# A change to a kernel

A Trainium2 kernel in raw Bass. Each change is traced through the code before it is run; then its result is given, and at the end why.

## The inputs

The reference program's inputs, by name, type and shape:

~~~text
L0_attn_X: float32 [1, 2048, 128]
L0_attn_Wq: float32 [128, 1024]
L0_attn_bq: float32 [1024]
L0_attn_Wk: float32 [128, 1024]
L0_attn_Wv: float32 [128, 1024]
L0_attn_Wproj: float32 [1024, 128]
L0_attn_bproj: float32 [128]
L0_attn_Wr: float32 [128, 160]
L0_attn_br: float32 [160]
L0_attn_b_nd: float32 [10, 128]
L0_ffn_W_router: float32 [128, 8]
L0_ffn_W_gate: float32 [8, 128, 256]
L0_ffn_b_gate: float32 [8, 256]
L0_ffn_W_up: float32 [8, 128, 256]
L0_ffn_b_up: float32 [8, 256]
L0_ffn_W_out: float32 [8, 256, 128]
L0_ffn_b_out: float32 [8, 128]
~~~

## The kernel

This version passes the check below. Parts that the changes do not touch are left out, as marked.

~~~python
from contextlib import ExitStack
import concourse.bass as bass
from concourse import mybir
ALU = mybir.AluOpType
ACT = mybir.ActivationFunctionType
F32 = mybir.dt.float32
F32R = mybir.dt.float32r
U32 = mybir.dt.uint32
I32 = mybir.dt.int32
X = mybir.AxisListType.X
PE_ONLY = [mybir.EngineType.PE]
P = 128
T, D = 2048, 128
GT = 512
NGROUP = T // GT
NBLK = GT // P
NB_ALL = T // P
E, M = 8, 256
H, DQ, NB = 16, 64, 10
NR = 4 * NB
STACK = ((0, 0, NR), (NR, 0, 64 - NR), (64, 0, NR), (64 + NR, 64 - NR, NR))
NPAIR = H // 2
NQ = 4 * NBLK
NP = 2 * NQ
NH = 4 * NQ
NQK = 16
NV = 8
V_SIDE = (0, 1, 1, 0, 0, 1, 1, 0)
LAG = 2
NEG = -1.0e9
EPS = 1.0e-5
SEGS = ((0, 4, 0), (4, 12, 1), (0, 8, 1), (8, 4, 0), (12, 4, 2))
NSEG = len(SEGS)
BUF_TILES = (15, 31, 15)
NT = [2 * nb + 7 for _, nb, _ in SEGS]
T0 = [sum(NT[:r]) for r in range(NSEG)]
NTILE = sum(NT)
MAXT, MAXB = max(NT), max(nb for _, nb, _ in SEGS)
PAIRS = [(r, i, min(2, NT[r] - i)) for r in range(NSEG) for i in range(0, NT[r], 2)]
P0 = [PAIRS.index((r, 0, 2)) for r in range(NSEG)] + [len(PAIRS)]
RUN1, RUN2 = (0, P0[2]), (P0[2], P0[5])
WS = 1536
FOLD_BANK = (4, 0, 1, 2, 6, 3, 4, 0)
RT = 15
# ... lines 45 to 53 stand in the diff
    extra = []
    o = route_step(g)
    if s in R_STEPS and g + 1 < NGROUP:
        extra.append(("rs", g + 1, R_STEPS.index(s)))
    if s >= NQ and g + 1 < NGROUP:
        extra.append(("e", g + 1, s - NQ))
    if s == X_STEP and g + 1 < NGROUP:
        extra.append(("t", g + 1))
    if s in Z_STEPS:
        extra.append(("z", g, Z_STEPS.index(s)))
    if s == o + 3 and g >= 1:
        extra.append(("x", 3 + g))
    if s == o + 4 and g >= 1:
        extra.append(("r", 3 + g))
    if s == o + 8 and g >= 2:
        extra.append(("p", g))
    return extra
def late(g, s):
    return s < 2 or (s >= 1 and bool(step_uses(g, s - 1)))
USES = [("p", 0), ("p", 1), ("bias",), ("t", 0)]
USES += [("e", 0, q) for q in range(4)]
for _g in range(NGROUP):
    for _s in range(NQ + LAG):
        if _s + 4 < NQ:
# ... lines 78 to 85 stand in the diff
USE = {u: i for i, u in enumerate(USES)}
NORMS = ["x0", "x1", "x2", "x3", "t0", "t1", "x4", "t2", "x5", "t3", "x6", "x7"]
NORM = {u: i for i, u in enumerate(NORMS)}
def stacked_heads(c0, c1):
    found = [(h, max(c0 - NB * h, 0), min(c1 - NB * h, NB)) for h in range(4)]
    return [(h, n0, n1) for h, n0, n1 in found if n0 < n1]
def v_count(j):
    return V_SIDE[:j + 1].count(V_SIDE[j])
def side_of(i):
    return i % 4 // 2
def tiles_before(m):
    return T0[PAIRS[m][0]] + PAIRS[m][1] if m < len(PAIRS) else NTILE
def stored_before(m, slot):
    return len([k for k in range(m) if k % 2 == slot])
def z_count(g, b):
    return 4 * g + b + 1
def macaron(nc, x_in, wq, bq, wk, wv, wproj, bproj, wr, br, brev, wrt, wg, bg, wu, bu, wo, bo, out):
    with ExitStack() as ctx:
        def sb(name, shape, dt=F32):
            return ctx.enter_context(nc.sbuf_tensor(name, shape, dt))
        def sem(name):
            return ctx.enter_context(nc.semaphore(name))
        skew = nc.dram_tensor("skew", (4, 4 * P * 2 * P), F32, kind="Internal").ap()
        brow = nc.dram_tensor("brow", (2, E, 512), F32, kind="Internal").ap()
        xs = [nc.dram_tensor(f"xs{i}", (n * P, D), F32, kind="Internal").ap() for i, n in enumerate(BUF_TILES)]
        ys = [nc.dram_tensor(f"ys{i}", (n * P, D), F32, kind="Internal").ap() for i, n in enumerate(BUF_TILES)]
        bank = [ctx.enter_context(nc.psum_tensor(f"bank{i}", [P, 512], F32)) for i in range(8)]
        acc, misc, ptb = bank[4], bank[5], bank[6:8]
        v_bank = [bank[6], bank[7], acc]
        w_all = sb("w_all", [P, E, WS], F32R)
        w_flat = w_all[:, :, :].rearrange("p e c -> p (e c)")
        b_all = sb("b_all", [P, D], F32R)
# ... lines 118 to 221 left out
        def hi_count(name):
            return order.index(name) + 1
        def lo_count(name):
            return order.index(name) + 1 - (14 if name.startswith("qkv") else 0)
        def pool_count(name):
            return order.index(name) + 1 - 14
# ... lines 228 to 270 left out
        def _(sp):
# ... lines 272 to 380 left out
            for g in range(NGROUP):
# ... lines 382 to 386 left out
                for q in range(4, NQ):
# ... lines 388 to 390 left out
                load_band(g, NQ - 1)
# ... lines 392 to 407 left out
        def _(pool):
# ... lines 409 to 428 left out
                                                 in_=src, in_offset=None).then_inc(scat_late if r == 2 and b >= NBLK else scat[r], 16)
            def scatter_all(r):
                b0, nb, buf = SEGS[r]
                pool.wait_ge(px_link[r], PX_IDX)
                pool.wait_ge(filled[buf], 16)
                for b in range(b0, b0 + nb):
                    scatter(r, b, range(2))
            def scatter_next(i):
                if i == 0:
                    pool.wait_ge(px_link[2], PX_IDX)
                    for q in range(4):
                        pool.wait_ge(xin_full[q], 16 * (RUN1[1] // 4))
                scatter(2, i // 2, (i % 2,))
            def rows_stored(r):
                for i, s in enumerate(ystored):
                    pool.wait_ge(s, 16 * stored_before(P0[r + 1], i))
            def gather_one(r, b, k):
                if r == 0:
                    dst, full = gb[:, b, k, :], ga_full[b]
                elif r == 1:
                    dst, full = gx[:, b % 2, k, :], ga_full[b % NBLK]
                else:
                    dst, full = gb2[:, b, k, :], ga2_full[b]
                nc.gpsimd.indirect_dma_start(out=dst, out_offset=None, in_=ys[SEGS[r][2]],
                                             in_offset=bass.IndirectOffsetOnAxis(ap=idx[:, k, b:b + 1], axis=0)).then_inc(full, 16)
            def gather_next(g, i):
                if i == 0:
                    pool.wait_ge(misc_full, USE["t", g - 1] + 1)
                elif i >= 4 and i % 2 == 0:
                    pool.wait_ge(comb, 4 * g + i // 2 - 1)
                gather_one(1, 4 * g + i // 2, i % 2)
# ... lines 460 to 467 stand in the diff
                        rstd_of(f"t{g + 1}")
                    if p == 2 * o + 2 and g >= 1:
                        rstd_of(f"x{3 + g}")
                    if p == 14 and g + 1 < NGROUP:
                        pool.wait_ge(s_full, g * NQ + 4)
                        nc.gpsimd.tensor_copy(kt[:, :, 0:P], kt[:, :, GT:GT + P]).then_inc(k_carried, 1)
                    if p == 20 and g + 1 < NGROUP:
                        pool.wait_ge(av_full, g * NP + 8)
                        nc.gpsimd.tensor_copy(vt[:, 0, :], vt[:, NBLK, :]).then_inc(v_carried, 1)
                    if p >= 4:
                        pool.wait_ge(pt_full, g * NP + p - 3)
                    pool.wait_ge(rc_ready, g * NP + p + 1)
                    ri = rsum[:, head_col(2 * p, 2)].unsqueeze(2).to_broadcast([P, 2, 256])
                    nc.gpsimd.tensor_tensor(pn_s[p % 4].rearrange("p (h c) -> p h c", h=2),
                                            ex_s[p % 4].rearrange("p (h c) -> p h c", h=2),
                                            ri, ALU.mult).then_inc(pn_ready, 1)
            nc.gpsimd.memset(zero, 0.0).then_inc(zeroed, 1)
            nc.gpsimd.memset(epst[:, :], EPS).then_inc(const_ready, 1)
            nc.gpsimd.memset(mhalf[:, :], -0.5).then_inc(const_ready, 1)
            nc.gpsimd.memset(mone[:, :], -1.0).then_inc(const_ready, 1)
            nc.gpsimd.memset(ident[:, :], 0.0).then_inc(const_ready, 1)
            nc.gpsimd.memset(tri[:, :, :], 1.0).then_inc(const_ready, 1)
            nc.gpsimd.memset(ltri_raw, 1.0).then_inc(const_ready, 1)
            nc.gpsimd.memset(ones[:, :].bitcast(F32), 1.0).then_inc(const_ready, 1)
            nc.gpsimd.memset(fold, 0.0).then_inc(const_ready, 1)
            nc.gpsimd.memset(xn_pro[:, :, P - 1:P], 1.0).then_inc(const_ready, 1)
            nc.gpsimd.memset(mask, 0.0).then_inc(const_ready, 1)
            nc.gpsimd.iota(iota_i, [[1, 32]], base=0, channel_multiplier=0).then_inc(iota_ready, 1)
            nc.gpsimd.iota(part_i, [[1, 1]], base=0, channel_multiplier=1).then_inc(iota_ready, 1)
            pool.wait_ge(const_ready, 10)
            affine(ident[:, :], [[-1, P]], 0, 1, 1.0, ALU.not_equal).then_inc(const_ready, 1)
            affine(fold, [[-1, P]], 0, 1, 1.0, ALU.not_equal).then_inc(const_ready, 1)
            affine(tri[:, :, :], [[1, E], [-1, E]], -1, 0, 0.0, ALU.is_ge).then_inc(const_ready, 1)
            affine(ltri_raw, [[1, P]], -1, -1, 0.0, ALU.is_ge).then_inc(const_ready, 1)
            affine(mask, [[1, P]], -(P - 1), 1, NEG, ALU.is_ge).then_inc(const_ready, 1)
            pool.wait_ge(const_ready, 15)
            affine(fold, [[0, P]], -(P - 1), 1, -1.0, ALU.not_equal).then_inc(const_ready, 1)
            pool.wait_ge(const_ready, 16)
            affine(fold, [[1, P]], -(P - 1), 0, 0.0, ALU.not_equal).then_inc(const_ready, 1)
            for q in range(4):
                rstd_of(f"x{q}")
            nc.gpsimd.memset(raw_bias[:, :], 0.0).then_inc(zeroed, 1)
            nc.gpsimd.memset(raw_r, 0.0).then_inc(zeroed, 1)
            nc.gpsimd.memset(raw_b, 0.0).then_inc(zeroed, 1)
            def split(name):
                pool.wait_ge(split_hi, hi_count(name))
                raw, hi, lo = piece[name]
                nc.gpsimd.tensor_tensor(lo, raw, hi.bitcast(F32), ALU.subtract).then_inc(split_lo_pool, 1)
            scatter_all(0)
            scatter_all(1)
            nc.gpsimd.memset(negs, NEG).then_inc(negs_ready, 1)
            rows_stored(0)
            for i in range(8):
                pool.wait_ge(gu_full, T0[1] + 5 + 2 * i)
                gather_one(0, i // 2, i % 2)
                if i < 6:
                    split(f"qkv{i}")
            pool.wait_ge(split_lo, lo_count("b"))
            pool.wait_ge(s_neg, 64)
            pool.wait_ge(misc_done, USE["bias",] + 1)
            pool.wait_ge(bb_ready, 1)
            nc.gpsimd.memset(kt[:, :, 0:P], 0.0).then_inc(kv_zeroed, 1)
            nc.gpsimd.memset(vt[:, 0, :], 0.0).then_inc(kv_zeroed, 1)
# ... lines 531 to 536 stand in the diff
                pool.wait_ge(xin_full[i], 16 * (RUN1[1] // 4))
            scatter(3, 8, range(2), (T0[2] + 1, 1))
            rstd_of("x7")
            for b in range(9, 12):
                scatter(3, b, range(2), (T0[2] + 3, 1))
            pool.wait_ge(px_link[4], PX_IDX)
            pool.wait_ge(filled[2], 16)
            for b in range(12, 16):
                scatter(4, b, range(2), (T0[2] + 18, 2))
            for r in (2, 3, 4):
                rows_stored(r)
                if r == 2:
                    pool.wait_ge(l_ready, NGROUP * NH)
                for b in range(SEGS[r][0], SEGS[r][0] + SEGS[r][1]):
                    for k in range(2):
                        if r < 4:
                            pool.wait_ge(gu_full, T0[r + 1] + 4 + 2 * (b - SEGS[r][0]) + k)
                        gather_one(r, b, k)
        @block.scalar
        def _(act):
            def split(name, loaded):
                act.wait_ge(*loaded)
                raw, hi, _ = piece[name]
                nc.scalar.activation(hi, raw, ACT.Copy).then_inc(split_hi, 1)
            def normalise(name):
                n = NORM[name]
                k = int(name[1:])
                _, _, _, rstd, _, nmr = norm_bufs(n)
                act.wait_ge(nmr_ready, n + 1)
                if name == "t1":
                    act.wait_ge(misc_full, USE["t", 0] + 1)
                if name == "x6":
# ... lines 569 to 635 left out
            def e_out(g, q):
                if g or q >= 2:
                    act.wait_ge(skew_stored[q % 2], 16 * (8 * g + q // 2))
                act.wait_ge(misc_full, USE["e", g, q] + 1)
                nc.scalar.activation(es[:, q % 2, :], misc[:, :], ACT.Copy).then_inc(misc_done, 1)
            def qk_out(g, i):
                act.wait_ge(qkv_full[0], g * (NQK // 2) + i // 4 * 2 + i % 2 + 1)
                src = bank[i % 4][:, :]
                if i < 8:
                    if i == 0 and g:
                        act.wait_ge(k_carried, g)
                    nc.scalar.activation(kt[:, i, P:], src, ACT.Copy).then_inc(qkv_done[0], 1)
                else:
                    nc.scalar.activation(qt[:, i - 8, :], src, ACT.Identity, scale=0.125,
                                         bias=bias[:, BQ + i - 8:BQ + i - 7]).then_inc(qkv_done[0], 1)
            def r_out(g, q):
                if g:
                    act.wait_ge(misc_full, USE["rs", g, q] + 1)
                else:
                    act.wait_ge(rs_full, q + 1)
                nc.scalar.activation(rs[:, q, :], (misc if g else ptb[q % 2])[:, :], ACT.Identity,
                                     bias=bias[:, BR + q:BR + q + 1]).then_inc(rs_hi, 1)
            def v_out(g, j):
                act.wait_ge(v_full[0], g * (NV // 2) + v_count(j))
                if j == 0 and g:
                    act.wait_ge(v_carried, g)
                c = 512 * (j % 2)
                nc.scalar.activation(vt[:, 1 + j // 2, c:c + 512], v_bank[j % 3][:, :], ACT.Copy).then_inc(v_done[0], 1)
            def qkv_first():
                act.wait_ge(kv_zeroed, 2)
                act.wait_ge(bq_scaled, 1)
                for i in (0, 1):
                    qk_out(0, i)
                r_out(0, 0)
                r_out(0, 1)
                qk_out(0, 4)
                qk_out(0, 5)
                r_out(0, 2)
                r_out(0, 3)
                for i in (8, 9, 12, 13):
# ... lines 676 to 683 stand in the diff
                for s in range(NQ + LAG):
                    if s == X_STEP - 1 and g + 1 < NGROUP:
                        normalise(f"t{g + 1}")
                    if s == X_STEP + 1 and g + 1 < NGROUP:
                        x_hi(g + 1)
                    if s == o + 2 and g >= 1:
                        normalise(f"x{3 + g}")
                    if s == o + 4 and g >= 1:
                        x_route(3 + g)
                    if s < NQ:
                        if s == 0:
                            nc.scalar.activation(warm[:, :], epst[:, 0:1], ACT.Exp)
                            e_out(g, 4)
                            v_out(g, 0)
                        if s + 4 < NQ and not late(g, s):
                            e_out(g, s + 4)
                        for i in range(4):
                            if (s, i) in ((0, 2), (1, 1), (1, 3)):
                                v_out(g, 3 if s == 0 else 4 if i == 1 else 7)
                            n = 4 * s + i
                            if i % 2 == 0 and (n >= 8 or g):
                                act.wait_ge(pn_ready, g * NP + n // 2 - 3)
                            act.wait_ge(l_ready, g * NH + n + 1)
                            nc.scalar.activation(ex_s[n // 2 % 4][:, 256 * (i % 2):256 * (i % 2) + 256], lg_s[i],
                                                 ACT.Exp, bias=nmx[:, head_col(n)], scale=-1.0,
                                                 accum_out=sums[:, head_col(n)]).then_inc(p_ready, 1)
                            if (s == 1 and i == 1) or (s >= 2 and s + 4 < NQ and late(g, s) and i == 0):
                                e_out(g, s + 4)
                    if s == o + 5 and g >= 1:
                        route_exp(1 + g)
# ... lines 714 to 731 stand in the diff
            normalise("x2")
            x_route(1)
            route_exp(0)
            normalise("x3")
            x_route(2)
            x_route(3)
            act.wait_ge(s_bb, 64)
            nc.scalar.activation(bgu_hi, raw_bgu, ACT.Copy).then_inc(bgu_hi_ready, 1)
            for e in range(6):
                split(f"gu{e}", (folded, e + 1))
            route_exp(1)
            for e in range(6, 8):
                split(f"gu{e}", (folded, e + 1))
            for i in range(4):
                split(f"wo{i}", (s_wo, 16))
            nc.scalar.activation(b_all[0:16, :], raw_bo, ACT.Copy).then_inc(bb_hi, 1)
            nc.scalar.activation(warm[:, :], epst[:, 0:1], ACT.Silu)
            xt_hi(0)
            for m in range(RUN1[0], RUN1[1] + 2):
                if m == 15:
                    split("r", (s_wr, 16 * len(STACK)))
                    split("b", (s_brev, 16 * sum(len(stacked_heads(c0, c1)) for _, c0, c1 in STACK)))
                    act.wait_ge(misc_full, USE["bias",] + 1)
                    nc.scalar.activation(bias[:, :], misc[:, 0:NBIAS], ACT.Copy).then_inc(misc_done, 1)
                if 8 <= m < 14:
                    split(f"qkv{m - 8}", (s_qkv[(m - 8) // 2], 16))
                if m == 22:
                    normalise("t0")
                if m == 23:
                    x_hi(0)
                tiles(RUN1, m)
# ... lines 763 to 780 left out
        def _(dve):
# ... lines 782 to 859 left out
            def place(r, links=range(1, PX + 1)):
# ... lines 861 to 960 left out
            def combine(f, b):
                n = NB_ALL * f + b
                if f == 0:
                    rows_ = gb[:, b, :, :] if b < NBLK else gx[:, b % 2, :, :]
                    dve.wait_ge(ga_full[b % NBLK], 32 * (b // NBLK + 1))
                else:
                    rows_ = gb2[:, b, :, :]
                    dve.wait_ge(ga2_full[b], 32)
                v.scalar_tensor_tensor(x[:, b, :], rows_[:, 0, :], wab[:, 0, b:b + 1], x[:, b, :], ALU.mult, ALU.add).then_inc(comb_a, 1)
                dve.wait_ge(comb_a, n + 1)
                v.scalar_tensor_tensor(x[:, b, :], rows_[:, 1, :], wab[:, 1, b:b + 1], x[:, b, :], ALU.mult, ALU.add).then_inc(comb, 1)
            def z_add(g, b):
                dve.wait_ge(misc_full, USE["z", g, b] + 1)
                o = x[:, 4 * g + b, :]
                v.tensor_tensor(o, misc[:, 0:P], o, ALU.add).then_inc(misc_done, 1)
                if b == 3:
                    dve.wait_ge(misc_done, USE["z", g, b] + 1)
                    v.memset(gate[:, 1:2], 0.0).then_inc(z_added, 1)
            def qk_out(g, i):
                dve.wait_ge(qkv_full[1], g * (NQK // 2) + i // 4 * 2 + i % 2 + 1)
                src = bank[i % 4][:, :]
                if i < 8:
                    if i == 2 and g:
                        dve.wait_ge(k_carried, g)
                    v.tensor_copy(kt[:, i, P:], src).then_inc(qkv_done[1], 1)
                else:
                    v.tensor_scalar(qt[:, i - 8, :], src, 0.125, bias[:, BQ + i - 8:BQ + i - 7],
                                    ALU.mult, ALU.add).then_inc(qkv_done[1], 1)
            def r_out(g, q):
                rows_ = slice(64, 64 + NR)
                dve.wait_ge(rs_hi, g * 4 + q + 1)
                ins = v.scalar_tensor_tensor(rs[rows_, q, :], (misc if g else ptb[q % 2])[rows_, :], bias[rows_, BR + q:BR + q + 1],
                                             rs[rows_, q, :].bitcast(F32), ALU.add, ALU.subtract)
                ins.then_inc(rs_lo, 1)
                if g:
                    dve.wait_ge(rs_lo, g * 4 + q + 1)
                    v.memset(gate[:, 3:4], 0.0).then_inc(misc_done, 1)
# ... lines 998 to 1004 left out
            def qkv_first():
                dve.wait_ge(kv_zeroed, 2)
                for i in (2, 3):
                    qk_out(0, i)
                for q in range(4):
                    r_out(0, q)
                qk_out(0, 6)
                qk_out(0, 7)
                for q in range(4):
                    e_masked(q)
                    if q >= 2:
                        qk_out(0, 8 + q)
                qk_out(0, 14)
                qk_out(0, 15)
            def qkv_next(g):
                qk_out(g, 6)
                qk_out(g, 7)
                z_add(g - 1, 3)
                for i in (10, 11, 14, 15):
                    qk_out(g, i)
            def v_out(g, j):
                dve.wait_ge(v_full[1], g * (NV // 2) + v_count(j))
                if j == 1 and g:
                    dve.wait_ge(v_carried, g)
                c = 512 * (j % 2)
                v.tensor_copy(vt[:, 1 + j // 2, c:c + 512], v_bank[j % 3][:, :]).then_inc(v_done[1], 1)
            def pt_out(g, p):
                if p >= 2:
                    dve.wait_ge(av_full, g * NP + p - 1)
                dve.wait_ge(pt_full, g * NP + p + 1)
                v.tensor_copy(pt_s[p % 2], ptb[p % 2][:, :]).then_inc(pt_done, 1)
            def recip(g, p):
                dve.wait_ge(p_ready, g * NH + 2 * p + 2)
                v.reciprocal(rsum[:, head_col(2 * p, 2)], sums[:, head_col(2 * p, 2)]).then_inc(rc_ready, 1)
            def attention(g):
                o = route_step(g)
                for s in range(NQ + LAG):
                    if s >= LAG:
                        pt_out(g, 2 * (s - LAG))
                    if 1 <= s <= NQ:
                        recip(g, 2 * s - 1)
                    if s >= LAG:
                        pt_out(g, 2 * (s - LAG) + 1)
                    if s == X_STEP + 1 and g + 1 < NGROUP:
# ... lines 1049 to 1054 stand in the diff
                        route_a(1 + g)
                    if s < NQ:
                        dve.wait_ge(s_full, g * NQ + s + 1)
                        dve.wait_ge(wide_full[s % 4], 16 * (4 * g + s // 4 + 1))
                        if s or g:
                            dve.wait_ge(p_ready, g * NH + 4 * s)
                        v.memset(gate[:, 0:1], 0.0)
                        for i in range(4):
                            n = 4 * s + i
                            v.tensor_tensor_reduce(out=lg_s[i],
                                                   in0=bank[2 * (s % 2) + i % 2][:, 256 * (i // 2):256 * (i // 2) + 256],
                                                   in1=wide[:, s % 4, 256 * i:256 * i + 256],
                                                   scale=-1.0, scalar=3.0e38, op0=ALU.add, op1=ALU.min,
                                                   accum_out=nmx[:, head_col(n)]).then_inc(l_ready, 1)
                        if s < 2:
                            v_out(g, (1, 5)[s])
# ... lines 1071 to 1079 stand in the diff
                            dve.wait_ge(z_added, g)
                            stats(f"x{3 + g}")
                        if g >= 1 and o + 5 <= s < o + 8:
                            first = (4, 7, 10, RT + 1)
                            route_b(1 + g, range(first[s - o - 5], first[s - o - 4]))
# ... lines 1085 to 1092 stand in the diff
                    if g == 3 and s >= NQ:
                        first = (2, 14, PX + 1)
                        place(3, range(first[s - NQ], first[s - NQ + 1]))
            for q in range(4):
                dve.wait_ge(s_x[q], 16)
                stats(f"x{q}")
            dve.wait_ge(iota_ready, 2)
            v.memset(sel1[:, :, :].bitcast(F32), 0.0).then_inc(part_link, 1)
            v.memset(sel2[:, :, :].bitcast(F32), 0.0).then_inc(part_link, 1)
            v.memset(b_all[:, :].bitcast(F32), 0.0).then_inc(part_link, 1)
            v.tensor_copy(nio[:, :], iota_i).then_inc(part_link, 1)
            v.tensor_copy(part[:, :], part_i).then_inc(part_link, 1)
            dve.wait_ge(part_link, 5)
            v.tensor_scalar(k128[:, :], nio[:, 0:MAXB], 128.0, None, ALU.mult).then_inc(part_link, 1)
            v.tensor_scalar(ge8[:, :], part[:, :], 7.5, None, ALU.is_gt).then_inc(part_link, 1)
            dve.wait_ge(part_link, 7)
            v.scalar_tensor_tensor(iotap[:, :], ge8[:, :], -8.0, part[:, :], ALU.mult, ALU.add).then_inc(part_link, 1)
            v.tensor_scalar(nge8[:, :], ge8[:, :], -1.0, None, ALU.mult).then_inc(part_link, 1)
            dve.wait_ge(part_link, 9)
            dve.wait_ge(const_ready, 17)
            v.tensor_copy(ltri[:, :], ltri_raw).then_inc(part_link, 1)
            dve.wait_ge(rt_full, 1)
            v.tensor_copy(rt_s[:, :], bank[7][:, 0:E]).then_inc(rt_ready, 1)
            route_a(0)
            route_b(0)
            place(0, range(1, 14))
            route_a(1)
            dve.wait_ge(bgu_hi_ready, 1)
            v.tensor_tensor(bgu_lo, raw_bgu, bgu_hi.bitcast(F32), ALU.subtract).then_inc(bgu_lo_ready, 1)
            route_b(1, range(4, RT_SEL + 1))
            for e in range(4):
                split(f"gu{e}")
            place(1, range(1, 14))
            for e in range(4, 8):
                split(f"gu{e}")
            place(0, range(14, 19))
            xt_lo(0)
            for m in range(RUN1[0], RUN1[1] + 2):
# ... lines 1131 to 1137 left out
                if m == 3:
                    place(0, range(19, PX + 1))
                if m == 4:
                    place(1, range(14, 19))
                if m == 5:
                    route_b(1, range(RT_SEL + 1, RT + 1))
                if m == 6:
                    place(1, range(19, PX + 1))
# ... lines 1146 to 1153 left out
                if m in (14, 16, 18, 20):
                    combine(0, (m - 14) // 2)
# ... lines 1156 to 1165 left out
            for m in range(first, RUN2[1] + 2):
                if m == first + 1:
                    z_add(3, 3)
# ... lines 1169 to 1175 left out
                if m == first + 7:
                    route_b(5, range(11, RT + 1))
                    place(4, range(1, 5))
                if m == first + 8:
                    place(4, range(5, 14))
                if m == first + 9:
                    place(4, range(14, PX + 1))
                tiles(RUN2, m)
                if P0[4] + 1 <= m < P0[4] + 5:
                    combine(1, 2 * (m - P0[4] - 1))
                    combine(1, 2 * (m - P0[4] - 1) + 1)
            for b in range(8, NB_ALL):
                combine(1, b)
        @block.tensor
        def _(pe):
# ... lines 1191 to 1320 left out
            def e_mm(g, q):
                claim(("e", g, q))
                blk = slice(P * (q // 4), P * (q // 4) + P)
                mm(misc[:, :], rs[:, q % 4, blk], b_mix[:, :], start=True, stop=True).then_inc(misc_full, 1)
            def qk(g, i):
                side = side_of(i)
                if i >= 4:
                    pe.wait_ge(qkv_done[side], g * (NQK // 2) + i // 4 * 2 + i % 2 - 1)
                elif g:
                    pe.wait_ge(l_ready, g * NH - (4 if i < 2 else 0))
                elif i == 3:
                    pe.wait_ge(xtl_ready, RUN1[1])
                else:
                    pe.wait_ge(hd_ready, tiles_before(RUN1[1]))
                a, c = (1, P * i) if i < 8 else (0, P * (i - 8))
                three(bank[i % 4][:, :], qkv_hi[:, a, c:c + P], qkv_lo[:, a, c:c + P],
                      xh[:, :], xl[:, :]).then_inc(qkv_full[side], 1)
            def r_mm(g, q):
                if g:
                    claim(("rs", g, q))
                elif q >= 2:
                    pe.wait_ge(rs_lo, q - 1)
                else:
                    pe.wait_ge(hl_ready, RUN1[1])
                three((misc if g else ptb[q % 2])[:, :], r_hi[:, q, :], r_lo[:, q, :], xh[:, :], xl[:, :]).then_inc(misc_full if g else rs_full, 1)
            def qkv_first():
                pe.wait_ge(misc_done, USE["t", 0] + 1)
                pe.wait_ge(split_lo, lo_count("b"))
                pe.wait_ge(split_lo_pool, pool_count("qkv5"))
                for i in range(4):
                    qk(0, i)
                r_mm(0, 0)
                r_mm(0, 1)
                qk(0, 4)
                qk(0, 5)
                r_mm(0, 2)
                r_mm(0, 3)
                qk(0, 6)
                qk(0, 7)
                for q in range(4):
                    pe.wait_ge(rs_lo, q + 1)
                    e_mm(0, q)
                    qk(0, 8 + q)
# ... lines 1364 to 1375 stand in the diff
                    pe.wait_ge(v_done[V_SIDE[j - 3]], g * (NV // 2) + v_count(j - 3))
                elif j == 2:
                    if g:
                        pe.wait_ge(av_done, g * (NP // 4))
                    else:
                        pe.wait_ge(ys_ready, RUN1[1])
                elif g:
                    pe.wait_ge(pt_done, g * NP)
                else:
                    pe.wait_ge(rs_lo, 4)
                t, c = P * (j // 2), 512 * (j % 2)
                three(v_bank[j % 3][:, :], xh[:, t:t + P], xl[:, t:t + P],
                      qkv_hi[:, 2, c:c + 512], qkv_lo[:, 2, c:c + 512]).then_inc(v_full[V_SIDE[j]], 1)
            def scores(g, s):
                b = s // 4
                if s >= 2:
                    pe.wait_ge(l_ready, g * NH + 4 * (s - 1))
                for jj in range(2):
                    j = 2 * (s % 4) + jj
                    for hh in range(2):
                        r = slice(64 * hh, 64 * hh + 64)
                        ins = mm(bank[2 * (s % 2) + hh][:, 256 * jj:256 * jj + 256], qt[r, j, P * b:P * b + P],
                                 kt[r, j, P * b:P * b + 2 * P], start=True, stop=True)
                ins.then_inc(s_full, 1)
            def pt(g, p):
                pe.wait_ge(pn_ready, g * NP + p + 1)
                if p >= 2:
                    pe.wait_ge(pt_done, g * NP + p - 1)
                for k in range(4):
                    ins = nc.tensor.transpose(ptb[p % 2][:, P * k:P * k + P], pn_s[p % 4][:, P * k:P * k + P], ident[:, :])
                ins.then_inc(pt_full, 1)
            def av(g, p):
                b, j = p // 8, p % 8
                if p % 4 == 0 and p:
                    pe.wait_ge(av_done, g * (NP // 4) + p // 4)
                pe.wait_ge(pt_done, g * NP + p + 1)
                for k in range(2):
                    for hh in range(2):
                        ins = mm(acc[64 * hh:64 * hh + 64, P * (p % 4):P * (p % 4) + P],
                                 vt[:, b + k, P * j + 64 * hh:P * j + 64 * hh + 64],
                                 pt_s[p % 2][:, 256 * hh + P * k:256 * hh + P * k + P], start=(k == 0), stop=(k == 1))
                ins.then_inc(av_full, 1)
            def project(g, b):
                claim(("z", g, b))
                pe.wait_ge(av_done, g * (NP // 4) + 2 * b + 2)
                blk = slice(P * b, P * b + P)
                mm(misc[:, 0:P], ident[:, :], bp_s[:, :], start=True, stop=False)
                for j in range(NPAIR):
                    ins = mm(misc[:, 0:P], qt[:, j, blk], wp_s[:, j, :], start=False, stop=(j == NPAIR - 1))
# ... lines 1425 to 1430 stand in the diff
                    p0 = 2 * (s - LAG)
                    if s >= NQ and g + 1 < NGROUP:
                        qk(g + 1, 4 * (s - NQ))
                        qk(g + 1, 4 * (s - NQ) + 1)
                    if s >= LAG:
                        if s == LAG:
                            pe.wait_ge(v_done[V_SIDE[6]], (g + 1) * (NV // 2))
                        pt(g, p0)
                        if s == LAG:
                            pe.wait_ge(v_done[V_SIDE[7]], (g + 1) * (NV // 2))
                        pt(g, p0 + 1)
                    if s + 4 < NQ and not late(g, s):
                        e_mm(g, s + 4)
                    if s < NQ:
                        scores(g, s)
                    elif s == NQ and g + 1 < NGROUP:
                        qk(g + 1, 2)
                    if s >= LAG:
                        av(g, p0)
                    if s + 4 < NQ and late(g, s):
# ... lines 1451 to 1464 stand in the diff
                    if s in Z_STEPS:
                        project(g, Z_STEPS.index(s))
                    if s == o + 3 and g >= 1:
                        x_turn(3 + g)
                    if s == o + 4 and g >= 1:
                        route(3 + g)
                    if s == o + 8 and g >= 2:
                        prefix(g)
            def fold_gu(e):
                pe.wait_ge(s_gu[e // 4], 32)
                if e in (1, 2, 3, 5):
                    pe.wait_ge(xT_done, FOLD_BANK[e] + 1)
                elif e == 4:
                    pe.wait_ge(rt_link, 1)
                elif e >= 6:
                    pe.wait_ge(split_lo, lo_count(f"gu{e - 6}"))
                mm(bank[FOLD_BANK[e]][:, :], fold, flat(raw_gu[:, e]), start=True, stop=True).then_inc(folded, 1)
            pe.wait_ge(const_ready, 17)
            pe.wait_ge(s_rt, 16)
            mm(bank[7][:, 0:E], fold, rt_raw[:, :], start=True, stop=True).then_inc(rt_full, 1)
            x_turn(0)
            pe.wait_ge(rt_ready, 1)
            route_first(0)
            x_turn(1)
            fold_gu(0)
            fold_gu(1)
            pe.wait_ge(part_link, 10)
            x_turn(2)
            prefix(0)
            x_turn(3)
            fold_gu(2)
            route_first(1)
            fold_gu(3)
            fold_gu(4)
            fold_gu(5)
            prefix(1)
            fold_gu(6)
            fold_gu(7)
            load_expert(0)
            xt(0)
            pe.wait_ge(split_lo, lo_count("gu7"))
# ... lines 1506 to 1524 left out
            for m in range(first, RUN2[1] + 2):
                tiles(RUN2, m)
                if m == first:
                    project(3, 3)
# ... lines 1529 to 1537 left out
def kernel(**inputs):
# ... lines 1539 to 1544 left out
    for name in _INS:
# ... lines 1546 to 1552 left out
        args.append(nc.dram_tensor(f"in_{name}", a.shape, _mybir.dt.from_np(a.dtype), kind="ExternalInput").ap())
    args.append(nc.dram_tensor("out_0", (T, D), _mybir.dt.float32, kind="ExternalOutput").ap())
# ... lines 1555 to 1557 left out
~~~

## The check

Each version is built for the chip and then run in the instruction-level simulator with its race detector on. The run must end, and the outputs must be finite and agree with the reference within bounds. A version can fail by a data race, a semaphore race, a deadlock, NaN or inf, wrong values, a read of memory that it has not written, or a refusal by the build. The simulator fills memory that was never written with NaN and refuses most reads of bytes that still belong to an earlier tile.

## Change 1, to the kernel above

~~~diff
--- before.py
+++ after.py
@@ -45,9 +45,9 @@
 RT_SEL = 9
 PX = 24
 PX_IDX, PX_TE = 13, 18
-X_STEP = 11
-Z_STEPS = (7, 12, 14)
-R_STEPS = (13, 14, 15, 16)
+X_STEP = 9
+Z_STEPS = (7, 11, 14)
+R_STEPS = (12, 13, 14, 15)
 def route_step(g):
     return 2 if g < NGROUP - 1 else 7
 def step_uses(g, s):
@@ -78,8 +78,10 @@
             USES.append(("e", _g, _s + 4))
         USES += step_uses(_g, _s)
     if _g + 1 < NGROUP:
-        USES += [("e", _g + 1, q) for q in (2, 3)]
+        USES.append(("e", _g + 1, 2))
     USES.append(("z", _g, 3))
+    if _g + 1 < NGROUP:
+        USES.append(("e", _g + 1, 3))
 USES += [("x", 7), ("r", 7), ("p", 4)]
 ROUNDS = [(0, 0, 4), (0, 4, 12)] + [(1, 4 * k, 4) for k in range(4)]
 ROUND_OF_SEG = (0, 1, 3, 4, 5)
@@ -460,8 +462,8 @@
             def attention(g):
                 o = route_step(g)
                 for p in range(NP):
-                    if g + 1 < NGROUP and p in range(2, 18, 2):
-                        gather_next(g + 1, p // 2 - 1)
+                    if g + 1 < NGROUP and p in (2, 4, 6, 8):
+                        gather_next(g + 1, p // 2 + 3)
                     if g == NGROUP - 1 and p % 2 == 0:
                         scatter_next(p // 2)
                     if p == 2 * X_STEP - 5 and g + 1 < NGROUP:
@@ -531,6 +533,9 @@
             rstd_of("t0")
             rows_stored(1)
             for g in range(NGROUP):
+                if g + 1 < NGROUP:
+                    for i in range(4):
+                        gather_next(g + 1, i)
                 attention(g)
             pool.wait_ge(px_link[3], PX_IDX)
             for i in range(4):
@@ -676,8 +681,9 @@
                     qk_out(0, i)
             def qkv_next(g):
                 e_out(g, 2)
+                qk_out(g, 8)
                 e_out(g, 3)
-                for i in (8, 9, 12, 13):
+                for i in (9, 12, 13):
                     qk_out(g, i)
             def attention(g):
                 o = route_step(g)
@@ -714,18 +720,16 @@
                     if s >= NQ and g + 1 < NGROUP:
                         qk_out(g + 1, 4 * (s - NQ))
                         qk_out(g + 1, 4 * (s - NQ) + 1)
-                    if s in R_STEPS and g + 1 < NGROUP:
-                        r_out(g + 1, R_STEPS.index(s))
-                    if s == NQ and g + 1 < NGROUP:
-                        e_out(g + 1, 0)
+                    if s >= NQ and g + 1 < NGROUP:
+                        e_out(g + 1, s - NQ)
                     if s >= LAG and (s - LAG) % 2 == 1:
                         u = (s - LAG) // 2
                         act.wait_ge(av_full, g * NP + 4 * u + 4)
                         nc.scalar.activation(qt[:, 4 * (u % 2):4 * (u % 2) + 4, P * (u // 2):P * (u // 2) + P],
                                              acc[:, :].rearrange("p (a t) -> p a t", a=4),
                                              ACT.Copy).then_inc(av_done, 1)
-                    if s == NQ + 1 and g + 1 < NGROUP:
-                        e_out(g + 1, 1)
+                    if s in R_STEPS and g + 1 < NGROUP:
+                        r_out(g + 1, R_STEPS.index(s))
             normalise("x0")
             x_route(0)
             normalise("x1")
@@ -1049,6 +1053,8 @@
                         x_lo(g + 1)
                     if s - 1 in Z_STEPS:
                         z_add(g, Z_STEPS.index(s - 1))
+                    if s - 1 in R_STEPS and g + 1 < NGROUP:
+                        r_out(g + 1, R_STEPS.index(s - 1))
                     if s == o + 9 and g >= 2:
                         place(g, (1,))
                     if s == o + 5 and g >= 1:
@@ -1071,9 +1077,9 @@
                         recip(g, 2 * s)
                         if s < 2:
                             v_out(g, (2, 6)[s])
-                        if s in (2, 4, 6, 8) and g + 1 < NGROUP:
-                            combine(0, 4 * g + 3 + s // 2)
-                        if s == 8 and g + 1 < NGROUP:
+                        if s in (0, 1, 4, 6) and g + 1 < NGROUP:
+                            combine(0, 4 * g + 4 + (0, 1, 4, 6).index(s))
+                        if s == 6 and g + 1 < NGROUP:
                             dve.wait_ge(comb, 4 * g + 8)
                             stats(f"t{g + 1}")
                         if s == o and g >= 1:
@@ -1085,8 +1091,6 @@
                     if s == NQ and g + 1 < NGROUP:
                         qk_out(g + 1, 2)
                         qk_out(g + 1, 3)
-                    if s in R_STEPS and g + 1 < NGROUP:
-                        r_out(g + 1, R_STEPS.index(s))
                     if g == 2 and o + 9 <= s < o + 13:
                         first = (2, 8, 14, 19, PX + 1)
                         place(2, range(first[s - o - 9], first[s - o - 8]))
@@ -1364,12 +1368,13 @@
                 for i in range(12, NQK):
                     qk(0, i)
             def qkv_next(g):
+                qk(g, 6)
                 e_mm(g, 2)
-                qk(g, 6)
-                e_mm(g, 3)
                 qk(g, 7)
                 project(g - 1, 3)
-                for i in range(8, NQK):
+                qk(g, 8)
+                e_mm(g, 3)
+                for i in range(9, NQK):
                     qk(g, i)
             def values(g, j):
                 if j >= 3:
@@ -1425,6 +1430,7 @@
                 ins.then_inc(misc_full, 1)
             def attention(g):
                 o = route_step(g)
+                values(g, 0)
                 pe.wait_ge(qkv_done[0], (g + 1) * (NQK // 2))
                 pe.wait_ge(qkv_done[1], (g + 1) * (NQK // 2))
                 for s in range(NQ + LAG):
@@ -1451,14 +1457,14 @@
                         e_mm(g, s + 4)
                     if s == NQ and g + 1 < NGROUP:
                         qk(g + 1, 3)
+                    if s >= NQ and g + 1 < NGROUP:
+                        e_mm(g + 1, s - NQ)
                     if s >= LAG:
                         av(g, p0 + 1)
                     if s in R_STEPS and g + 1 < NGROUP:
                         r_mm(g + 1, R_STEPS.index(s))
-                    if s >= NQ and g + 1 < NGROUP:
-                        e_mm(g + 1, s - NQ)
                     if s < 2:
-                        for j in range(4 * s, 4 * s + 4):
+                        for j in range(4 * s or 1, 4 * s + 4):
                             values(g, j)
                     if s == X_STEP and g + 1 < NGROUP:
                         t_turn(g + 1)
~~~

### Trace

1. The hunks, in order.
- Constants: X_STEP 11→9, Z_STEPS (7,12,14)→(7,11,14), R_STEPS (13..16)→(12..15). These move uses of the PSUM bank `misc`, counted by `misc_full`/`misc_done`.
- USES tail: the order becomes e(g+1,2), z(g,3), e(g+1,3).
- Pool: gathers 0..3 run before attention(g), gathers 4..7 at p = 2,4,6,8 (`gx`, `ga_full`, `comb`).
- ACT: qkv_next takes qk_out 8 between two e_outs; e_out(g+1,s-NQ) precedes the av copy; r_out moves to the end of the step (`rs`, `es`).
- DVE: r_out moves from the end of step s to step s+1, after z_add; combines move to s = 0,1,4,6 and stats to s = 6.
- PE: qkv_next is reordered, values(g,0) comes first in attention, and e_mm(g+1,.) precedes av(p0+1).

2. USES against PE issue order. step_uses lists rs, e, t, z, x, r, p. PE now issues e_mm(g+1) before r_mm, but e falls at s = 16,17 and rs at 12..15, so they share no step. In the tail PE issues e_mm(g,2), project(g-1,3), e_mm(g,3), which matches the new USES. The numbering agrees.

3. Does the tail hang? DVE runs qk_out 6, 7, then z_add(g-1,3). PE runs qk6, e_mm2, qk7, project, qk8, e_mm3. qk8 needs `qkv_done[0]` ≥ 8g+3, that is qk_out 0, 1 and 4, which ACT does at s = 16 and 17. ACT then does e_out 2, qk_out 8, e_out 3. Every wait looks back, so the tail drains.

4. Are the gathers safe? For g+1, i = 0..3 fill both `gx` slots after `misc_full` reaches USE["t", g]+1, and t(g) follows group g's combines. i = 4 waits for `comb` ≥ 4(g+1)+1, set by the combine at s = 0; i = 6 waits for one more, set at s = 1. DVE s = 4 needs gathers 4 and 5 (p = 2,4). DVE s = 6 needs 6 and 7 (p = 6,8), and Pool reaches p = 8 with recip(7) from DVE s = 4. No cycle there. Whether `gx` shares bytes with another buffer is in the omitted allocations.

5. The t chain: stats at DVE s = 6, rstd at Pool p = 2·9−5 = 13, normalise at ACT s = 8, t_turn at PE s = 9, x_hi and x_lo at s = 10. Pool reaches p = 13 after pn 12, which needs recip(12) from DVE s = 6 and pt(8) from PE s = 6. In g = 1, x4 keeps its place in NORMS: stats at 2, rstd at p = 6, normalise at 4. This chain closes.

6. Does r_out overwrite `rs` while it is read? The last reader in group g is e_mm(g,15) at s = 11. r_mm(g+1,0) comes at s = 12 with a later use number, and ACT r_out waits for its `misc_full`. The write follows the read.

7. Which steps hold two uses of `misc`, other than the e at the top? `misc` is one whole bank: r_mm writes `misc[:, :]`, project writes `misc[:, 0:P]` with start=True. Each use opens with `claim(...)`. Its body is omitted, but a safe claim must hold until the earlier use is consumed.
Before the change, s = 14 held rs(g+1,1) and z(g,2), with DVE r_out in its own step: the removed line `if s in R_STEPS and g + 1 < NGROUP` stood at the end of DVE step s. PE could therefore finish step 14 with no help from PE step 15.
After it, s = 14 holds rs(g+1,2) and z(g,2), and the consumer is under `if s - 1 in R_STEPS`, at DVE s = 15.

8. Can DVE reach that r_out while PE sits in step 14? Take g = 0. PE at s = 14: pt(24), pt(25), scores(14), av(24), av(25), r_mm(1,2), then project(0,2). project runs `claim(("z", g, b))` and needs `misc_done` to count rs(1,2). That count comes only from DVE r_out(1,2): `v.memset(gate[:, 3:4], 0.0).then_inc(misc_done, 1)`.
DVE at s = 15 opens with pt_out(0,26), which waits for `pt_full` ≥ 27. pt(26) is issued by PE at s = 15, behind project(0,2). DVE then does recip(29) and pt_out(27), and only then z_add(0,2)'s slot test (s−1 = 14) followed by r_out(1,2). In that order z_add(0,2), too, stands before r_out(1,2): it waits for `misc_full` of z(0,2), which PE issues only after the claim.
So PE waits for DVE r_out, and DVE waits for a pt and a project that PE has yet to issue. Two cycles meet at one point.

9. Could another engine break it? ACT r_out(1,2) at s = 14 supplies only `rs_hi`; it waits for `misc_full` of rs and then passes. No other printed line raises `misc_done` for rs. DVE's queue is strict FIFO by the Trainium skill's PSUM page, so r_out cannot pass pt_out. On PE the TensorE page allows only LDWEIGHTS to be pulled ahead; matmuls stay in program order, so pt(26) cannot overtake project. The cycle stands.

10. Do the earlier steps of g = 0 get there? s = 11: z(0,1) needs `av_done` ≥ 4, from u = 3 at ACT s = 9. s = 12: r_mm(1,0) claims after z_add(0,1) at DVE s = 12, whose pt_outs need only pt(20) and pt(21), issued by PE at the top of s = 12. s = 13: r_mm(1,1) claims rs(1,0), consumed at DVE s = 13 after pt(22) and pt(23), likewise already issued. So the stop comes at s = 14.

11. The same shape occurs in g = 3: Z_STEPS now has 11 and route_step is 7, so route(6) at s = 11 follows project(3,1), whose z_add is at DVE s = 12 behind pt_out(20). It would hang too, but is met later.

12. values(g,0) moved ahead waits on `pt_done` ≥ 32g, or `rs_lo` ≥ 4 for g = 0, both already due. This closes.

13. Weighing: the step-14 cycle in group 0 depends on queue order alone and holds on every schedule. The only escape is a claim that does not wait for rs, which would make a race on `misc` instead. A hang in attention(0) is the forecast.

Verdict before the run: it deadlocks (chance of passing: 3 in 100).

### Result

The version deadlocked.

~~~text
DeadlockException: Deadlock detected!
simulate(): machine quiescent with 12 timeline(s) still parked — deadlock:
  Core 0: ACT waits for DVE, DVE waits for PE, PE waits for ACT.
  Core 0: ACT is stuck at I-2380 (Activation, kernel.py:713): logits_ready (Sem225) is 60 and must be >= 61. DVE I-13785 (ISA, kernel.py:1070) would add 1, but comes 10 instructions after I-4565, where DVE is stuck; 195 more instructions would add to it.
  Core 0: DVE is stuck at I-4565 (TensorCopy, kernel.py:1039): pt_full (Sem229) is 26 and must be >= 27. PE I-9032 (Matmult, kernel.py:1410) would add 1, but comes 14 instructions after I-9017, where PE is stuck; 101 more instructions would add to it.
  Core 0: PE is stuck at I-9017 (EventSemaphore, just before kernel.py:1427): misc_done (Sem140) is 25 and must be >= 26. ACT I-2399 (Activation, kernel.py:645) would add 1, but comes 11 instructions after I-2380, where ACT is stuck; 84 more instructions would add to it.
  Core 0: PL is stuck at I-1064 (TensorTensor, kernel.py:483): re
~~~

## Trying a fix

Steps 7 and 8 found it: PE's `misc_done` 25, wanting 26, is z(0,2)'s claim on rs(1,2); DVE's `pt_full` 26, wanting 27, is `pt_out(0,26)`. The message is cut at PL. Step 11's z(3,1)/r(6) slip is mended too: the two uses get separate steps.

~~~diff
--- before.py
+++ after.py
@@ -47,6 +47,6 @@
 PX_IDX, PX_TE = 13, 18
 X_STEP = 9
-Z_STEPS = (7, 11, 14)
-R_STEPS = (12, 13, 14, 15)
+Z_STEPS = (7, 12, 16)
+R_STEPS = (11, 13, 14, 15)
 def route_step(g):
     return 2 if g < NGROUP - 1 else 7
~~~

Steps 11 to 16 now hold rs, z, rs, rs, rs, z, so each claim meets a consumer whose `pt` PE has already issued. At 16, e is freed by ACT before z; in group 3, p at 15 and r at 11 stand apart from z. USES follows the tuples. The risk is r_mm at 11, one step after x_hi and x_lo, if a left-out release of t is early, or a hidden fault in later groups. Passing is more likely than not. Chance of passing: 76 in 100.

The patched version passed the check.

The run confirms that the order drains to the end without a race in the simulator; the patched version was not run on a chip. The patch cures the fault. It keeps the delayed `r_out` and gives up one placement of the change: z(g,1) returns to 12. z(g,2), which the change had left at 14, moves to 16, and rs(g+1,0) moves from 12 to 11. Separating z(3,1) from r(6) was not tested alone, and the forecast's worry about the release of t rested on left-out lines.

## Why change 1 failed

The deciding rule is in the code's queue order: an owed increment must not sit behind work that the waiter issues later. Before the change, DVE's `r_out` ran at the end of its own step, ahead of the next step's `pt_out`, which protected the shared step 14. The Trainium skill's hang page lists unsatisfiable semaphore waits as a cause of hangs, so a chip would likely hang too (not run).

The trace in hindsight. Step 8 decided it, with steps 7 and 9. Step 9 holds: ACT had passed its step-14 `r_out` and stood at step 15's exp. The message says that PE waits for ACT because an ACT instruction at line 645, in `e_out`, would also add to `misc_done`. That `e_out` belongs to a later use, e(g+1,0), which PE issues only at step 16. By USES the 26th count is the one that rs(1,2) owes, and DVE's `r_out` gives it. Step 7 rested on the omitted body of `claim`; the reported wait bears it out. Step 11's second hang, `route(6)` after `project(3,1)` at step 11, rests on the omitted `route` and was not run; the patched version moves that project to 12, so it lacks the pairing. Step 4's doubt about `gx` bytes rested on left-out allocations; the patched version passed with the gathers as changed.

To carry over. When a use of a shared single-bank buffer, or its consumer, is moved to another software-pipeline step, check each step in which the producer claims that bank twice: the second claim must not wait on a consumer that stands behind a wait for work which the producer issues after that claim.
